# A change to a kernel

A Trainium2 kernel in Tile. Each change is traced through the code before it is run; then its result is given, and at the end why.

## The inputs

From the reference program:

~~~python
kernel_name = 'mk_prb_d1_jaxref_r8_3d8673'
~~~

The reference program's inputs, by name, type and shape:

~~~text
L0_attn_x: float32 [2, 1024, 256]
L0_attn_qkv_w: float32 [16, 48]
L0_attn_conv_w0: float32 [8, 1, 3, 3]
L0_attn_conv_b0: float32 [8]
L0_attn_conv_w1: float32 [8, 1, 3, 3]
L0_attn_conv_b1: float32 [8]
L0_attn_proj_w: float32 [16, 16]
L0_attn_proj_b: float32 [16]
L0_attn_ln_w: float32 [16]
L0_attn_ln_b: float32 [16]
L0_ffn_gate_weight: float32 [16, 256]
L0_ffn_e_score_correction_bias: float32 [16]
L0_ffn_gate_proj: float32 [16, 176, 256]
L0_ffn_up_proj: float32 [16, 176, 256]
L0_ffn_down_proj: float32 [16, 256, 176]
L0_ffn_shared_gate_w: float32 [352, 256]
L0_ffn_shared_up_w: float32 [352, 256]
L0_ffn_shared_down_w: float32 [256, 352]
~~~

## The kernel

This version passes the check below.

~~~python
from contextlib import ExitStack
import concourse.bass as bass
import concourse.tile as tile
from concourse import mybir
from concourse._compat import with_exitstack
from concourse.masks import make_identity
F32 = mybir.dt.float32
F16 = mybir.dt.float16
BF16 = mybir.dt.bfloat16
I32 = mybir.dt.int32
AF = mybir.ActivationFunctionType
ALU = mybir.AluOpType
AX = mybir.AxisListType
PE = mybir.EngineType.PE
DVE = mybir.EngineType.DVE
ACT = mybir.EngineType.Activation
PSUM = bass.MemoryType.PSUM
DRAM = bass.MemoryType.DRAM
P = 128
B, H, W = 2, 1024, 256
C = 16
HD = 8
WIN = 8
NW = 4
E, I = 16, 176
HI = I // 2
NG, PER = 4, 4
TOPG, TOPK = 2, 6
SCALE = 2.5
EPS = 1e-5
UNITS = E * I
NCH = 25
ROUTED = UNITS // P
NBLK = 4
TB = 512
ROWS = B * H
NTL = ROWS // P
ROW = W + E
NX = 32
EARLY = 4
KEYBITS = 13
@with_exitstack
def csw_block_moe(ctx: ExitStack, tc: tile.TileContext, x, qkv_w, conv_w0, conv_b0, conv_w1, conv_b1,
                  proj_w, proj_b, ln_w, ln_b, gate_w, e_bias, w1, w2, out):
    nc = tc.nc
    const = ctx.enter_context(tc.tile_pool(name="const", bufs=1))
    big = ctx.enter_context(tc.tile_pool(name="big", bufs=1))
    work = ctx.enter_context(tc.tile_pool(name="work", bufs=1))
    small = ctx.enter_context(tc.tile_pool(name="small", bufs=2))
    route = ctx.enter_context(tc.tile_pool(name="route", bufs=1))
    dram = ctx.enter_context(tc.tile_pool(name="dram", bufs=1, space=DRAM))
    ps_u = ctx.enter_context(tc.tile_pool(name="ps_u", bufs=3, space=PSUM))
    ps_t = ctx.enter_context(tc.tile_pool(name="ps_t", bufs=1, space=PSUM))
    ps_m = ctx.enter_context(tc.tile_pool(name="ps_m", bufs=2, space=PSUM))
    def by_hl(t):
        return t.rearrange("(p l) d -> p l d", l=16)
    x_rows = x.rearrange("b r d -> (b r) d")
    xx = big.tile([P, 16, ROW], F32, name="xx", tag="xx")
    for g in range(4):
        (nc.sync if g % 2 == 0 else nc.scalar).dma_start(out=xx[:, 4 * g : 4 * g + 4, 0:W],
                                                         in_=by_hl(x_rows)[:, 4 * g : 4 * g + 4, :])
    ident = const.tile([P, P], F32, name="ident")
    make_identity(nc, ident)
    eps = const.tile([P, 1], F32, name="eps")
    nc.vector.memset(eps, EPS)
    def table_of(function):
        t = small.tile([P, 1], F32, name="warm")
        nc.scalar.activation(t, eps, function)
    table_of(AF.Sqrt)
    gw = const.tile([P, 2, E], F32, name="gw")
    nc.sync.dma_start(out=gw, in_=gate_w.rearrange("(h p) e -> p h e", p=P))
    def spread(name, v):
        t = const.tile([P, v.shape[0]], F32, name=name)
        nc.gpsimd.dma_start(out=t, in_=v.partition_broadcast(P))
        return t
    ebias = spread("ebias", e_bias)
    def counted(name, pattern, mult, dtypes, base=0):
        n = pattern[-1][1]
        ints = small.tile([P, n], I32, name=name + "_i", tag=f"ints{n}")
        nc.gpsimd.iota(ints, pattern=pattern, base=base, channel_multiplier=mult)
        out_ = []
        for d in dtypes:
            t = const.tile([P, n], d, name=f"{name}_{len(out_)}")
            nc.vector.tensor_copy(t, ints)
            out_.append(t)
        return out_
    (row_h,) = counted("row", [[1, P]], 0, [F16])
    row_f, row_i = counted("srow", [[1, 16]], 0, [F32, F16])
    (part_no,) = counted("part", [[0, 1]], 1, [F32])
    one_f = const.tile([P, 1], F32, name="one_f")
    nc.vector.memset(one_f, 1.0)
    row_no, row_noh = counted("nat", [[1, 16]], 16, [F32, F16])
    ones = const.tile([P, P], BF16, name="ones")
    nc.vector.memset(ones, 1.0)
    again = const.tile([P, 16, 16], F32, name="again")
    nc.vector.memset(again, 1.0)
    nc.vector.memset(again[:, :, 0:1], 0.0)
    top = const.tile([P, E], I32, name="top")
    nc.vector.memset(top, 1 << (KEYBITS - 1))
    one_row = const.tile([1, P], F32, name="one_row")
    nc.vector.memset(one_row, 1.0)
    base_row = const.tile([1, 16], F32, name="base_row")
    for c in range(16):
        n = sum(P // 2 if k % 2 == 0 else P for k in range(c)) + (((16 - c) * P - 1) / 2 if c % 2 == 0 else 0)
        nc.gpsimd.memset(base_row[:, c : c + 1], n)
    less = const.tile([P, 2], BF16, name="less")
    nc.vector.memset(less[:, 0:1], -0.5)
    nc.vector.memset(less[:, 1:2], -1.0)
    w1s = big.tile([P, 2, 2, UNITS], F32, name="w1s")
    w2s = big.tile([HI, 2, E, W], F32, name="w2s")
    room = big.tile([P, 4096], F32, name="room", tag="oT")
    NS = NCH - ROUTED
    w1h = room[:, 0 : 4 * NS * P].rearrange("p (a h n) -> p a h n", a=2, h=2)
    w2h = room[:, 4 * NS * P : 4 * NS * P + NS * W].rearrange("p (m d) -> p m d", m=NS)
    hmr = room[:, 4 * NS * P + NS * W : 4 * NS * P + NS * W + 3 * TB].rearrange("p (m n) -> p m n", m=3)
    lower = room[:, 4096 - E * E :].rearrange("p (e f) -> p e f", e=E)
    nc.gpsimd.memset(lower, 1.0)
    nc.gpsimd.affine_select(out=lower, in_=lower, pattern=[[1, E], [-1, E]], compare_op=ALU.is_gt, fill=0.0,
                            base=0, channel_multiplier=0)
    w2_flat = w2.rearrange("m p d -> (m p) d")
    for m in range(NS):
        nc.sync.dma_start(out=w1h[:, :, :, P * m : P * m + P], in_=w1[ROUTED + m])
        nc.sync.dma_start(out=w2h[:, m], in_=w2[ROUTED + m])
    out_rows = out.rearrange("b r d -> (b r) d")
    nc.sync.dma_start(out=out_rows, in_=x_rows)
    for m in range(ROUTED):
        nc.sync.dma_start(out=w1s[:, :, :, P * m : P * m + P], in_=w1[m])
    for s in range(2):
        for q in range(4):
            nc.sync.dma_start(out=w2s[:, s, 4 * q : 4 * q + 4, :],
                              in_=w2_flat[0:UNITS].rearrange("(e s p) d -> s p e d", s=2, p=HI)[s, :, 4 * q : 4 * q + 4])
    lw = spread("lw", ln_w)
    lb = spread("lb", ln_b)
    pb = spread("pb", proj_b)
    qpT = const.tile([4 * C, C], F32, name="qpT")
    nc.gpsimd.dma_start(out=qpT[0 : 3 * C, :], in_=qkv_w.rearrange("i k -> k i"))
    nc.gpsimd.dma_start(out=qpT[3 * C : 4 * C, :], in_=proj_w.rearrange("i k -> k i"))
    wvT = const.tile([C, C], F32, name="wvT")
    nc.gpsimd.dma_start(out=wvT, in_=qkv_w.rearrange("i k -> k i")[2 * C : 3 * C, :])
    tp = const.tile([C, 5], F32, name="tp")
    nc.gpsimd.memset(tp, 0.0)
    taps0, taps1 = (w.rearrange("(c k) -> c k", k=9) for w in (conv_w0, conv_w1))
    nc.gpsimd.dma_start(out=tp[0:HD, 0:3], in_=taps0[:, 3:6])
    for col, k in ((1, 4), (3, 1), (4, 7)):
        nc.gpsimd.dma_start(out=tp[HD:C, col : col + 1], in_=taps1[:, k : k + 1])
    cbc = const.tile([C, 1], F32, name="cbc")
    nc.gpsimd.dma_start(out=cbc[0:HD, :], in_=conv_b0.unsqueeze(1))
    nc.gpsimd.dma_start(out=cbc[HD:C, :], in_=conv_b1.unsqueeze(1))
    band = const.tile([P, 3, 8], F32, name="band")
    nc.gpsimd.memset(band, 1.0)
    for d, shift in enumerate((0, 1, -1)):
        nc.gpsimd.affine_select(out=band[:, d, :], in_=band[:, d, :], pattern=[[-C, 8]], compare_op=ALU.is_ge,
                                fill=0.0, base=C * shift, channel_multiplier=1)
        nc.gpsimd.affine_select(out=band[:, d, :], in_=band[:, d, :], pattern=[[C, 8]], compare_op=ALU.is_ge,
                                fill=0.0, base=C - 1 - C * shift, channel_multiplier=-1)
    xw_d = dram.tile([ROWS, ROW], F32, name="xw_d")
    xnT = big.tile([P, 2, 16, P], F32, name="xnT")
    pl = ps_t.tile([P, 16, E], F32, tag="h", name="pl", padded_shape=[P, 32, E])
    def statistics(g):
        st = small.tile([P, 4, 6], F32, name="st")
        mv = small.tile([P, 4, 2], F32, name="mv")
        for l in range(4):
            nc.vector.bn_stats(out=st[:, l, :], in_=xx[:, 4 * g + l, 0:W])
        for l in range(4):
            nc.vector.bn_aggr(out=mv[:, l, :], in_=st[:, l, :])
        rs = small.tile([P, 4], F32, name="rs")
        nc.scalar.activation(rs, mv[:, :, 1], AF.Sqrt, bias=eps)
        return mv, rs
    def normalized(g, mv, rs):
        off = small.tile([P, 4], F32, name="off")
        nc.vector.reciprocal(rs, rs)
        nc.vector.scalar_tensor_tensor(off, mv[:, :, 0], -1.0, rs, op0=ALU.mult, op1=ALU.mult)
        rows = [xx[:, 4 * g + l, 0:W] for l in range(4)]
        for l in range(4):
            nc.scalar.activation(rows[l], rows[l], AF.Identity, bias=off[:, l : l + 1], scale=rs[:, l : l + 1])
        for h in range(2):
            pt = ps_m.tile([P, 4, P], F32, tag="m", name="pt")
            for l in range(4):
                nc.tensor.transpose(pt[:, l, :], rows[l][:, P * h : P * h + P], ident)
            to = xnT[:, h, 4 * g : 4 * g + 4, :]
            if h == 0:
                nc.scalar.copy(to, pt)
            else:
                nc.vector.tensor_copy(to, pt)
    def logits(g):
        plT = ps_t.tile([E, TB], F32, tag="y0", name="plT")
        for h in range(2):
            nc.tensor.matmul(plT, lhsT=gw[:, h, :], rhs=xnT[:, h, 4 * g : 4 * g + 4, :].rearrange("p l q -> p (l q)"),
                             start=(h == 0), stop=(h == 1))
        lT = work.tile([E, TB], F32, tag="xo", name="lT")
        nc.scalar.copy(lT, plT)
        for l in range(4):
            nc.tensor.transpose(pl[:, 4 * g + l, :], lT[:, P * l : P * l + P], ident[0:E, 0:E])
    def shared_steps():
        ysh = big.tile([P, 16, W], F32, name="ysh", tag="ysum")
        made, hms = {}, {}
        def products(k, m):
            pg = ps_u.tile([P, TB], F32, tag="u", name="pg")
            pu = ps_u.tile([P, TB], F32, tag="u", name="pu") if m % 2 else ps_t.tile([P, TB], F32, tag="y1", name="pu")
            for half, ps in ((0, pg), (1, pu)):
                for h in range(2):
                    nc.tensor.matmul(ps, lhsT=w1h[:, half, h, P * m : P * m + P],
                                     rhs=xnT[:, h, 4 * k : 4 * k + 4, :].rearrange("p l q -> p (l q)"), start=(h == 0),
                                     stop=(h == 1))
            made[k, m] = pg, pu
        def gated(k, m):
            pg, pu = made.pop((k, m))
            hm = hmr[:, m]
            nc.scalar.activation(hm, pg, AF.Silu)
            nc.vector.tensor_tensor(hm, hm, pu, ALU.mult)
            hms[k, m] = hm
        def down(k, c):
            py = ps_t.tile([P, W], F32, tag=("y0", "h")[c % 2], name="py", padded_shape=[P, TB])
            for m in range(3):
                nc.tensor.matmul(py, lhsT=hms[k, m][:, P * c : P * c + P], rhs=w2h[:, m], start=(m == 0), stop=(m == 2))
            nc.scalar.copy(ysh[:, 4 * k + c, :], py)
            if c == 3:
                nc.gpsimd.dma_start(out=by_hl(out_rows)[:, 4 * k : 4 * k + 4, :], in_=ysh[:, 4 * k : 4 * k + 4, :],
                                    accum_op=ALU.add)
        for k in range(NBLK):
            for m in range(2):
                yield 3.4
                products(k, m)
                if k:
                    gated(k, m)
            if k == 0:
                yield 0.1
                gated(k, 0)
                gated(k, 1)
            yield 3.4
            products(k, 2)
            gated(k, 2)
            for c in range(4):
                yield 1.3
                down(k, c)
        yield None
    share = shared_steps()
    spent = [0.0, next(share)]
    def meanwhile(until):
        while spent[1] is not None and spent[0] + spent[1] <= until:
            spent[0] += spent[1]
            spent[1] = next(share)
    held = statistics(0)
    for g in range(4):
        now, held = held, statistics(g + 1) if g < 3 else None
        normalized(g, *now)
        if g > 0:
            logits(g - 1)
        meanwhile((0, 3.4, 6.8, 6.8)[g])
    table_of(AF.Sigmoid)
    logits(3)
    full = [P, 16, E]
    tmp = work.tile([P, 8, 16, E], F32, tag="qk", name="tmp")
    sc, ch, above, level, nth, wt, t6, t7 = (tmp[:, n] for n in range(8))
    nc.scalar.activation(sc, pl, AF.Sigmoid)
    table_of(AF.Silu)
    nc.vector.tensor_tensor(ch, sc, ebias.unsqueeze(1).to_broadcast(full), ALU.add)
    meanwhile(9)
    chg = ch.rearrange("p c (g j) -> p (c g) j", j=PER)
    a0, a1, a2, a3 = (chg[:, :, j] for j in range(PER))
    tt = [t_.rearrange("p c e -> p (c e)")[:, 64 * n : 64 * n + 64] for t_ in (t6, t7) for n in range(4)]
    nc.vector.tensor_tensor(tt[0], a0, a1, ALU.max)
    nc.vector.tensor_tensor(tt[1], a0, a1, ALU.min)
    nc.vector.tensor_tensor(tt[2], a2, a3, ALU.max)
    nc.vector.tensor_tensor(tt[3], a2, a3, ALU.min)
    nc.vector.tensor_tensor(tt[4], tt[0], tt[2], ALU.max)
    nc.vector.tensor_tensor(tt[5], tt[0], tt[2], ALU.min)
    nc.vector.tensor_tensor(tt[1], tt[1], tt[3], ALU.max)
    nc.vector.tensor_tensor(tt[5], tt[5], tt[1], ALU.max)
    gs = tt[6].rearrange("p (c g) -> p c g", g=NG)
    nc.vector.tensor_tensor(gs.rearrange("p c g -> p (c g)"), tt[4], tt[5], ALU.add)
    meanwhile(12)
    gfull = [P, 16, NG, NG]
    gt = work.tile(gfull, F32, tag="v", name="gt")
    eq = work.tile(gfull, F32, tag="xo", name="eq")
    them, me = gs.unsqueeze(2).to_broadcast(gfull), gs.unsqueeze(3).to_broadcast(gfull)
    nc.vector.tensor_tensor(gt, them, me, ALU.is_gt)
    nc.vector.tensor_tensor(eq, them, me, ALU.is_equal)
    nc.vector.tensor_tensor(eq, eq, lower[:, 0:NG, 0:NG].unsqueeze(1).to_broadcast(gfull), ALU.mult)
    nc.vector.tensor_tensor(gt, gt, eq, ALU.add)
    grank = tt[7].rearrange("p (c g) -> p c g", g=NG)
    nc.vector.tensor_reduce(out=grank, in_=gt, axis=AX.X, op=ALU.add)
    nc.vector.tensor_scalar(grank, grank, float(TOPG), None, op0=ALU.is_lt)
    nc.vector.tensor_tensor(chg, chg, grank.rearrange("p c g -> p (c g)").unsqueeze(2).to_broadcast([P, 64, PER]),
                            ALU.mult)
    meanwhile(15)
    top8 = route.tile([P, 16, 8], F32, name="top8")
    for c in range(16):
        nc.vector.max(out=top8[:, c, :], in_=ch[:, c, :])
    sixth = top8[:, :, TOPK - 1 : TOPK].to_broadcast(full)
    need = route.tile([P, 16], F32, name="need")
    nc.vector.tensor_tensor(above, ch, sixth, ALU.is_gt)
    nc.vector.tensor_tensor(level, ch, sixth, ALU.is_equal)
    nc.vector.tensor_reduce(out=need, in_=above, axis=AX.X, op=ALU.add)
    nc.vector.tensor_scalar(need, need, -1.0, float(TOPK), op0=ALU.mult, op1=ALU.add)
    def scan(to, of):
        flat = [t.rearrange("p a b -> p (a b)") for t in (to, again, of)]
        nc.vector.tensor_tensor_scan(flat[0], flat[1], flat[2], 0.0, op0=ALU.mult, op1=ALU.add)
    meanwhile(19)
    scan(nth, level)
    nc.vector.tensor_tensor(nth, nth, need.unsqueeze(2).to_broadcast(full), ALU.is_le)
    nc.vector.tensor_tensor(nth, nth, level, ALU.mult)
    sel = above
    nc.vector.tensor_tensor(sel, sel, nth, ALU.add)
    meanwhile(22)
    ws = route.tile([P, 16], F32, name="ws")
    nc.vector.tensor_tensor(wt, sel, sc, ALU.mult)
    nc.vector.tensor_reduce(out=ws, in_=wt, axis=AX.X, op=ALU.add)
    nc.vector.tensor_scalar(ws, ws, 1e-20, None, op0=ALU.add)
    nc.vector.reciprocal(ws, ws)
    nc.vector.scalar_tensor_tensor(xx[:, :, W:ROW], wt, SCALE, ws.unsqueeze(2).to_broadcast(full), op0=ALU.mult,
                                   op1=ALU.mult)
    for g in range(4):
        nc.sync.dma_start(out=by_hl(xw_d)[:, 4 * g : 4 * g + 4, :], in_=xx[:, 4 * g : 4 * g + 4, :])
    meanwhile(25)
    nsel = route.tile([P, E], F32, name="nsel")
    nselb = route.tile([P, E], BF16, name="nselb")
    nc.vector.tensor_reduce(out=nsel, in_=sel.rearrange("p c e -> p e c"), axis=AX.X, op=ALU.add)
    nc.vector.tensor_copy(nselb, nsel)
    pn_ = ps_m.tile([P, E], F32, tag="m", name="pn_")
    nc.tensor.matmul(pn_, lhsT=ones, rhs=nselb, start=True, stop=True)
    count = route.tile([P, E], F32, name="count")
    nc.vector.tensor_copy(count, pn_)
    square = [P, E, E]
    them, me = count.unsqueeze(1).to_broadcast(square), count.unsqueeze(2).to_broadcast(square)
    nc.vector.tensor_tensor(t6, them, me, ALU.is_lt)
    nc.vector.tensor_tensor(t7, them, me, ALU.is_equal)
    nc.vector.tensor_tensor(t7, t7, lower, ALU.mult)
    nc.vector.tensor_tensor(t6, t6, t7, ALU.add)
    rank = route.tile([P, E], F32, name="rank")
    ranki = route.tile([P, 2, E], I32, name="ranki")
    bit = route.tile([P, E], F32, name="bit")
    nc.vector.tensor_reduce(out=rank, in_=t6, axis=AX.X, op=ALU.add)
    nc.vector.tensor_copy(ranki[:, 0], rank)
    nc.vector.tensor_tensor(ranki[:, 1], top, ranki[:, 0], ALU.logical_shift_right)
    nc.vector.tensor_copy(bit, ranki[:, 1])
    key = route.tile([P, 16], F32, name="key")
    nc.vector.tensor_tensor(t7, sel, bit.unsqueeze(1).to_broadcast(full), ALU.mult)
    nc.vector.tensor_reduce(out=key, in_=t7, axis=AX.X, op=ALU.add)
    nc.vector.scalar_tensor_tensor(key, key, float(ROWS), row_no, op0=ALU.mult, op1=ALU.add)
    kb = work.tile([P, 16, P], F32, tag="prod", name="kb")
    for q in (3, 2, 1, 0):
        pk = ps_m.tile([P, 4, P], F32, tag="m", name="pk")
        for l in range(4):
            c = 4 * q + l
            nc.tensor.transpose(pk[:, l, :], key[:, c : c + 1].to_broadcast([P, P]), ident)
        (nc.vector.tensor_copy if q % 2 else nc.scalar.copy)(kb[:, 4 * q : 4 * q + 4, :], pk)
    along = route.tile([P, 16], F32, name="along")
    down_ = ps_m.tile([P, 16], F32, tag="m", name="down_")
    nc.tensor.matmul(down_, lhsT=one_row, rhs=base_row, start=True, stop=False)
    for c in range(15, -1, -1):
        n = 16 - c
        later = kb[:, c:16, :].rearrange("p c q -> p (c q)")
        beats = work.tile([P, 16, P], BF16, tag="f1024", name="beats", bufs=3)
        to = beats[:, 0:n].rearrange("p c q -> p (c q)")
        if c % 2 == 0:
            nc.scalar.activation(to, later, AF.Sign, bias=key[:, c : c + 1], scale=-1.0, accum_out=along[:, c : c + 1])
        else:
            nc.vector.tensor_scalar(to, later, key[:, c : c + 1], None, op0=ALU.is_lt, op1=ALU.add,
                                    accum_out=along[:, c : c + 1])
        for k in range(1, n):
            nc.tensor.matmul(down_[:, c + k : c + k + 1], lhsT=beats[:, k, :], rhs=less[:, c % 2 : c % 2 + 1], start=False,
                             stop=(c == 0 and k == 15))
        meanwhile(32 + (15 - c) * 0.9)
    pos = route.tile([P, 8, 2], F32, name="pos")
    halves = [t.rearrange("p (n two) -> p n two", two=2) for t in (along, down_)]
    nc.vector.scalar_tensor_tensor(pos[:, :, 0], halves[0][:, :, 0], 0.5, halves[1][:, :, 0], op0=ALU.mult, op1=ALU.add)
    nc.vector.tensor_tensor(pos[:, :, 1], halves[0][:, :, 1], halves[1][:, :, 1], ALU.add)
    pos = pos.rearrange("p n two -> p (n two)")
    cut = route.tile([P, 3, 16], I32, name="cut")
    place = route.tile([P, 2, 16], F16, name="place")
    nc.vector.tensor_copy(cut[:, 2], pos)
    nc.vector.tensor_scalar(cut[:, 0], cut[:, 2], 7, None, op0=ALU.logical_shift_right)
    nc.vector.tensor_scalar(cut[:, 1], cut[:, 2], P - 1, None, op0=ALU.bitwise_and)
    nc.vector.tensor_copy(place, cut[:, 0:2])
    ohp = work.tile([P, 16, P], F16, tag="v", name="ohp")
    oht = work.tile([P, 2, 16, NTL], F16, tag="prod", name="oht")
    selh = route.tile([P, 16, E], F16, name="selh")
    nc.vector.tensor_copy(selh, sel)
    wide, flat = [P, 8, P], [P, 16, NTL]
    nc.vector.tensor_tensor(oht[:, 0], row_i.unsqueeze(1).to_broadcast(flat), place[:, 0].unsqueeze(2).to_broadcast(flat),
                            ALU.is_equal)
    nc.vector.tensor_tensor(oht[:, 1], oht[:, 0], row_noh.unsqueeze(2).to_broadcast(flat), ALU.mult)
    phas = ps_m.tile([NTL, E], F32, tag="m", name="phas")
    for c in range(16):
        nc.tensor.matmul(phas, lhsT=oht[:, 0, c, :], rhs=selh[:, c, :], start=(c == 0), stop=(c == 15))
    pof = ps_m.tile([P, NTL], F32, tag="m", name="pof")
    for n in range(2):
        nc.vector.tensor_tensor(ohp[:, 8 * n : 8 * n + 8], row_h.unsqueeze(1).to_broadcast(wide),
                                place[:, 1, 8 * n : 8 * n + 8].unsqueeze(2).to_broadcast(wide), ALU.is_equal)
        for c in range(8 * n, 8 * n + 8):
            nc.tensor.matmul(pof, lhsT=ohp[:, c, :], rhs=oht[:, 1, c, :], start=(c == 0), stop=(c == 15))
    of = route.tile([P, NTL], I32, name="of")
    nc.vector.tensor_copy(of, pof)
    square = [NTL, NTL, E]
    has = route.tile([NTL, E], F32, name="has")
    nth_t = route.tile([NTL, E], F32, name="nth_t")
    diag = work.tile(square, BF16, tag="hm", name="diag", bufs=3)
    first = work.tile([NTL, TOPK, E], F32, tag="hm", name="first", bufs=3)
    e6t = route.tile([NTL, TOPK], F32, name="e6t")
    diag6 = route.tile([NTL, NTL, TOPK], BF16, name="diag6")
    nc.vector.tensor_scalar(has, phas, 0.0, None, op0=ALU.is_gt)
    nc.vector.tensor_tensor_scan(nth_t, one_f[0:NTL].to_broadcast([NTL, E]), has, 0.0, op0=ALU.mult, op1=ALU.add)
    nc.vector.tensor_tensor(nth_t, nth_t, has, ALU.mult)
    per_tile = ident[0:NTL, 0:NTL].unsqueeze(2)
    nc.vector.tensor_tensor(first, nth_t.unsqueeze(1).to_broadcast([NTL, TOPK, E]),
                            row_f[0:NTL, 1 : TOPK + 1].unsqueeze(2).to_broadcast([NTL, TOPK, E]), ALU.is_equal)
    nc.vector.tensor_tensor(first, first, row_f[0:NTL].unsqueeze(1).to_broadcast([NTL, TOPK, E]), ALU.mult)
    nc.vector.tensor_reduce(out=e6t, in_=first, axis=AX.X, op=ALU.add)
    nc.vector.tensor_tensor(diag6, e6t.unsqueeze(1).to_broadcast([NTL, NTL, TOPK]),
                            per_tile.to_broadcast([NTL, NTL, TOPK]), ALU.mult)
    pe6 = ps_m.tile([1, NTL * TOPK], F32, tag="m", name="pe6")
    nc.tensor.matmul(pe6, lhsT=ones[0:NTL, 0:1], rhs=diag6.rearrange("p t k -> p (t k)"), start=True, stop=True)
    e6 = route.tile([1, NTL * TOPK], I32, name="e6")
    nc.vector.tensor_copy(e6, pe6)
    nc.vector.tensor_tensor(diag, nth_t.unsqueeze(1).to_broadcast(square), per_tile.to_broadcast(square), ALU.mult)
    pf = ps_m.tile([P, NTL, E], F32, tag="m", name="pf")
    nc.tensor.matmul(pf.rearrange("p t e -> p (t e)"), lhsT=ones[0:NTL, :], rhs=diag.rearrange("p t e -> p (t e)"),
                     start=True, stop=True)
    nth2 = nth
    nc.vector.tensor_copy(nth2, pf)
    meanwhile(54)
    NXM = NTL * (E - TOPK)
    xrow = route.tile([1, 3, NXM], I32, name="xrow")
    xflat = xrow.rearrange("p a n -> p (a n)")
    left = route.tile([1, 1], I32, name="left")
    def extras_listed():
        pair_i = work.tile([P, NTL, E], I32, tag="xd", name="pair_i", bufs=2)
        nc.gpsimd.iota(pair_i, pattern=[[E, NTL], [1, E]], base=1, channel_multiplier=0)
        pair_no, more, upto = t7, wt, above
        nc.vector.tensor_copy(pair_no, pair_i)
        nc.vector.tensor_scalar(more, nth2, float(TOPK), None, op0=ALU.is_gt)
        nc.vector.tensor_tensor_scan(upto.rearrange("p t e -> p (t e)"), one_f.to_broadcast([P, NTL * E]),
                                     more.rearrange("p t e -> p (t e)"), 0.0, op0=ALU.mult, op1=ALU.add)
        yield
        xnum = route.tile([P, 4], F32, name="xnum")
        nc.vector.tensor_scalar(xnum[:, 2:3], upto[:, NTL - 1, E - 1 : E], float(-NX), 0.0, op0=ALU.add, op1=ALU.max)
        nc.vector.tensor_copy(left, xnum[0:1, 2:3])
        nc.vector.tensor_tensor(upto, upto, more, ALU.mult)
        for q in range(2):
            nc.vector.tensor_scalar(xnum[:, 3:4], part_no, 1.0 + P * q, None, op0=ALU.add)
            nc.vector.tensor_scalar(more, upto, xnum[:, 3:4], None, op0=ALU.is_equal)
            nc.vector.tensor_tensor(more, more, pair_no, ALU.mult)
            nc.vector.tensor_reduce(out=xnum[:, q : q + 1], in_=more.rearrange("p t e -> p (t e)"), axis=AX.X, op=ALU.add)
        yield
        px = ps_m.tile([1, 2, P], F32, tag="m", name="px")
        for q in range(2):
            nc.tensor.matmul(px[:, q, :], lhsT=xnum[:, q : q + 1], rhs=ident, start=True, stop=True)
        pxf = px.rearrange("p q n -> p (q n)")[:, 0:NXM]
        nc.vector.tensor_copy(xrow[:, 0], pxf)
        nc.vector.tensor_scalar(xrow[:, 2], pxf, -1.0, 0.0, op0=ALU.add, op1=ALU.max)
        nc.vector.tensor_scalar(xrow[:, 1], xrow[:, 2], 4, None, op0=ALU.logical_shift_right)
        nc.vector.tensor_scalar(xrow[:, 2], xrow[:, 2], E - 1, None, op0=ALU.bitwise_and)
        yield
    def weights_prepared():
        qp8 = work.tile([4 * C, 8, C], F32, tag="xd", name="qp8", bufs=2)
        nc.vector.tensor_copy(qp8, qpT.unsqueeze(1).to_broadcast([4 * C, 8, C]))
        yield
        pqp = ps_m.tile([P, 4 * C], F32, tag="m", name="pqp")
        nc.tensor.transpose(pqp, qp8.rearrange("k t c -> k (t c)"), ident[0 : 4 * C, 0 : 4 * C])
        qprep = const.tile([P, 4 * C], F32, name="qprep")
        nc.vector.tensor_copy(qprep, pqp)
        yield
        qrep, prep = qprep[:, 0 : 3 * C], qprep[:, 3 * C : 4 * C]
        for s in range(3):
            nc.vector.tensor_tensor(wq[:, s], qrep[:, C * s : C * s + C].unsqueeze(1).to_broadcast([P, 8, C]),
                                    band[:, 0, :].unsqueeze(2).to_broadcast([P, 8, C]), ALU.mult)
        yield
        def centred(v):
            m = small.tile([P, 1], F32, tag="cm", name="cm")
            nc.vector.tensor_reduce(out=m, in_=v, axis=AX.X, op=ALU.add)
            nc.vector.tensor_scalar(m, m, 1.0 / C, None, op0=ALU.mult)
            nc.vector.tensor_scalar(v, v, m, None, op0=ALU.subtract)
        centred(prep)
        centred(pb)
        yield
        nc.vector.tensor_tensor(wp, prep.unsqueeze(1).to_broadcast([P, 8, C]),
                                band[:, 0, :].unsqueeze(2).to_broadcast([P, 8, C]), ALU.mult)
        rd = const.tile([C, 5, C], F32, name="rd")
        nc.vector.tensor_tensor(rd, prep[0:C, :].unsqueeze(1).to_broadcast([C, 5, C]),
                                tp.unsqueeze(2).to_broadcast([C, 5, C]), ALU.mult)
        wvr = work.tile([C, 2, 8, C], F32, tag="xd", name="wvr", bufs=2)
        nc.vector.tensor_copy(wvr[:, 0], wvT.unsqueeze(1).to_broadcast([C, 8, C]))
        nc.vector.tensor_copy(wvr[:, 1].rearrange("p t c -> p (t c)"), cbc.to_broadcast([C, P]))
        yield
        pm = ps_m.tile([P, 6, C], F32, tag="m", name="pm")
        nc.tensor.matmul(pm[:, 0:5, :].rearrange("p d c -> p (d c)"), lhsT=wvr[:, 0].rearrange("p t c -> p (t c)"),
                         rhs=rd.rearrange("p d c -> p (d c)"), start=True, stop=True)
        nc.tensor.matmul(pm[:, 5, :], lhsT=wvr[:, 1].rearrange("p t c -> p (t c)"), rhs=prep[0:C, :], start=True,
                         stop=True)
        nc.vector.tensor_tensor(pb, pb, pm[:, 5, :], ALU.add)
        mm = const.tile([P, 5, C], F32, name="mm")
        nc.vector.tensor_copy(mm, pm[:, 0:5, :])
        yield
        ppb = ps_m.tile([P, P], F32, tag="m", name="ppb")
        pb8 = work.tile([P, 8, C], F32, tag="xd", name="pb8", bufs=2)
        nc.vector.tensor_copy(pb8, pb.unsqueeze(1).to_broadcast([P, 8, C]))
        nc.tensor.transpose(ppb, pb8.rearrange("p t c -> p (t c)"), ident)
        nc.vector.tensor_copy(pbc, ppb[:, 0:1])
        yield
        part = work.tile([P, 2, 8, C], F32, tag="xd", name="part", bufs=2)
        def banded(to, tap, d):
            nc.vector.tensor_tensor(to, mm[:, tap, :].unsqueeze(1).to_broadcast([P, 8, C]),
                                    band[:, d, :].unsqueeze(2).to_broadcast([P, 8, C]), ALU.mult)
        banded(lp[:, 0], 1, 0)
        banded(part[:, 0], 0, 1)
        banded(part[:, 1], 2, 2)
        banded(lp[:, 1], 3, 0)
        banded(lp[:, 2], 4, 0)
        nc.vector.tensor_tensor(lp[:, 0], lp[:, 0], part[:, 0], ALU.add)
        nc.vector.tensor_tensor(lp[:, 0], lp[:, 0], part[:, 1], ALU.add)
        yield
    wq = const.tile([P, 3, 8, C], F32, name="wq")
    wp = const.tile([P, 8, C], F32, name="wp")
    lp = const.tile([P, 3, 8, C], F32, name="lp")
    pbc = const.tile([P, 1], F32, name="pbc")
    oT = big.tile([P, 4, 2, 4, P], F32, name="oT", tag="oT")
    def attention(b, h):
        steps = []
        qk = work.tile([P, 2, 2, 8, WIN, HD], F32, tag="qk", name=f"qk{b}{h}")
        v = work.tile([P, 2, 8, HD, WIN], F32, tag="v", name=f"v{b}{h}")
        s = work.tile([P, 16, WIN, WIN], F32, tag="f1024", name=f"s{b}{h}", bufs=3)
        o = work.tile([P, 16, WIN, HD], F32, tag="f1024", name=f"o{b}{h}", bufs=3)
        xo = work.tile([P, 8, 8, C], F32, tag="xo", name=f"xo{b}{h}")
        sums = small.tile([P, 16, WIN], F32, name=f"sums{b}{h}", tag="sums")
        rows = work.tile([P, 8, P], F32, tag="f1024", name=f"rows{b}{h}", bufs=3)
        full = [P, NW, WIN, WIN, HD]
        def gather():
            for i in range(2):
                nc.scalar.copy(rows[:, 4 * i : 4 * i + 4].rearrange("p i (w r) -> p i w r", r=4),
                               xnT[:, h, :, 64 * b : 64 * b + 64].rearrange("p (i r) (w u) -> p u i w r", r=4, u=2)[:, i])
        def project(i):
            pq = ps_m.tile([P, 3, 8, C], F32, tag="m", name="pq")
            nc.tensor.matmul(pq.rearrange("p s t c -> p (s t c)"), lhsT=rows[:, i],
                             rhs=wq.rearrange("p s t c -> p (s t c)"), start=True, stop=True)
            nc.scalar.copy(qk[:, :, 0, i], pq[:, 0:2, :, 0:HD])
            nc.scalar.copy(qk[:, :, 1, :, i], pq[:, 0:2, :, HD:C])
            nc.scalar.copy(v[:, 0, i], pq[:, 2, :, 0:HD].rearrange("p t c -> p c t"))
            nc.scalar.copy(v[:, 1, :, :, i], pq[:, 2, :, HD:C])
        held = {}
        def products(n):
            pr = work.tile([P, NW, WIN, WIN, HD], F32, tag="prod", name="pr")
            br, m = n // 8, n % 8
            q_, k_ = (qk[:, part, br, m : m + NW] for part in range(2))
            nc.vector.tensor_tensor(pr, q_.unsqueeze(3).to_broadcast(full), k_.unsqueeze(2).to_broadcast(full), ALU.mult)
            held[n] = pr
        def scores(n):
            nc.vector.tensor_reduce(out=s[:, n : n + NW], in_=held.pop(n), axis=AX.X, op=ALU.add)
        rows_s = s.rearrange("p n q k -> p (n q) k")
        def highest():
            top = small.tile([P, P], F32, tag="top", name="top")
            nc.vector.tensor_reduce(out=top, in_=rows_s, axis=AX.X, op=ALU.max)
            nc.vector.tensor_tensor(rows_s, rows_s, top.unsqueeze(2).to_broadcast([P, P, WIN]), ALU.subtract)
            nc.scalar.activation(rows_s, rows_s, AF.Exp, scale=HD**-0.5)
        def totals():
            nc.vector.tensor_reduce(out=sums.rearrange("p n q -> p (n q)"), in_=rows_s, axis=AX.X, op=ALU.add)
            nc.vector.reciprocal(sums, sums)
        def weighted(n):
            pr = work.tile([P, NW, WIN, HD, WIN], F32, tag="prod", name="pv")
            br, m = n // 8, n % 8
            nc.vector.tensor_tensor(pr, s[:, n : n + NW].unsqueeze(3).to_broadcast(full),
                                    v[:, br, m : m + NW].unsqueeze(2).to_broadcast(full), ALU.mult)
            held[n] = pr
        def values(n):
            nc.vector.tensor_reduce(out=o[:, n : n + NW], in_=held.pop(n), axis=AX.X, op=ALU.add)
        def divide():
            for br in range(2):
                to = xo[:, :, :, HD * br : HD * br + HD]
                if br:
                    to = to.rearrange("p i t c -> p t i c")
                nc.vector.tensor_tensor(to, o[:, 8 * br : 8 * br + 8],
                                        sums[:, 8 * br : 8 * br + 8, :].unsqueeze(3).to_broadcast([P, 8, WIN, HD]),
                                        ALU.mult)
        def transposed(i):
            po = ps_m.tile([P, 4, P], F32, tag="m", name="po")
            for j in range(4):
                nc.tensor.transpose(po[:, j, :], xo[:, i + j].rearrange("p t c -> p (t c)"), ident)
            to = oT.rearrange("p g h r (b w i) -> p g h b i w r", b=B, i=2)[:, :, h, b, i // 4]
            nc.scalar.copy(to, po.rearrange("p j (w r) -> p j w r", r=4))
        steps.append((512, gather))
        for i in range(8):
            steps.append((512, lambda i=i: project(i)))
        for n in range(0, 16, NW):
            steps.append((2048, lambda n=n: products(n)))
            steps.append((2048, lambda n=n: scores(n)))
        steps.append((2048, highest))
        for n in range(0, 16, NW):
            steps.append((2048, lambda n=n: weighted(n)))
            if n == 0:
                steps.append((2048, totals))
            steps.append((2048, lambda n=n: values(n)))
        steps.append((1024, divide))
        for i in (0, 4):
            steps.append((512, lambda i=i: transposed(i)))
        return steps
    def edges():
        xe = [work.tile([P, 2, 4, P], F32, tag=tag, name="xe") for tag in ("v", "xo")]
        for t in xe:
            nc.gpsimd.memset(t, 0.0)
        pairs = xnT.rearrange("p h l (q e) -> p l h q e", e=2)
        for h in range(2):
            above, below = (t[:, h].rearrange("p l (q e) -> p l q e", e=2) for t in xe)
            nc.vector.tensor_copy(above[:, :, :, 1], pairs[:, 12:16, h, :, 0])
            nc.vector.tensor_copy(below[:, :, :, 0], pairs[:, 0:4, h, :, 1])
        return xe
    def attended(g, h, xe, att):
        if h == 0:
            xr = work.tile([P, 4, W], F32, tag="f1024", name="xr", bufs=3)
            nc.sync.dma_start(out=xr, in_=by_hl(xw_d)[:, 4 * g : 4 * g + 4, 0:W])
            room_ = [work.tile([P, 2, TB], F32, tag="f1024", name=name, bufs=3) for name in ("a", "sq")]
            xrs[g] = [xr] + room_
        xr, a_, sq_ = xrs[g]
        pp = ps_m.tile([P, 4, P], F32, tag="m", name="pp")
        terms = [(lp[:, 0], xnT[:, h, 4 * g : 4 * g + 4, :]),
                 (lp[:, 1], xnT[:, h, 4 * g - 4 : 4 * g, :] if g > 0 else xe[0][:, h]),
                 (lp[:, 2], xnT[:, h, 4 * g + 4 : 4 * g + 8, :] if g < 3 else xe[1][:, h]),
                 (wp, oT[:, g, h])]
        for n, (l_, r_) in enumerate(terms):
            nc.tensor.matmul(pp.rearrange("p l q -> p (l q)"), lhsT=l_.rearrange("p t c -> p (t c)"),
                             rhs=r_.rearrange("p l q -> p (l q)"), start=(n == 0), stop=(n == len(terms) - 1))
        aT = a_[:, h].rearrange("p (l q) -> p l q", l=4)
        nc.scalar.activation(aT, pp, AF.Identity, bias=pbc)
        pa = ps_m.tile([P, 4, P], F32, tag="m", name="pa")
        for l in range(4):
            nc.tensor.transpose(pa[:, l, :], aT[:, l, :], ident)
        rows_a = pa.rearrange("p l (t c) -> p (l t) c", c=C)
        wide = [P, 32, C]
        sq, a = (t[:, h].rearrange("p (n c) -> p n c", c=C) for t in (sq_, a_))
        nc.scalar.activation(sq, rows_a, AF.Square)
        var = small.tile([P, 32], F32, tag="var", name="var")
        nc.vector.tensor_reduce(out=var, in_=sq, axis=AX.X, op=ALU.add)
        nc.scalar.activation(var, var, AF.Sqrt, bias=eps, scale=1.0 / C)
        nc.vector.reciprocal(var, var)
        nc.vector.tensor_tensor(a, rows_a, var.unsqueeze(2).to_broadcast(wide), ALU.mult)
        nc.vector.tensor_tensor(a, a, lw.unsqueeze(1).to_broadcast(wide), ALU.mult)
        nc.vector.tensor_tensor(a, a, lb.unsqueeze(1).to_broadcast(wide), ALU.add)
        for m in range(2):
            to = att[m].rearrange("p n (l d) -> p n l d", d=16)[:, :, 4 * g : 4 * g + 4, 8 * h : 8 * h + 8]
            one = a.rearrange("p (l t) c -> p c l t", t=8)[:, 8 * m : 8 * m + 8]
            two = xr.rearrange("p l (t c) -> p c l t", c=C)[:, 8 * m : 8 * m + 8, :, 8 * h : 8 * h + 8]
            nc.vector.tensor_tensor(to, one, two, ALU.add)
    xrs = {}
    xsT = big.tile([P, NTL, 2, P], F32, name="xsT", tag="xx")
    ysum = big.tile([P, NTL, W], F32, name="ysum", tag="ysum")
    nc.gpsimd.memset(ysum[:, EARLY:NTL, :], 0.0)
    wsrt = route.tile([P, 1 + NTL * E], F32, name="wsrt")
    nc.gpsimd.memset(wsrt[:, 0:1], 0.0)
    w6 = route.tile([P, NTL * TOPK], F32, name="w6")
    st_ = {}
    def sorted_tile(t):
        xg = work.tile([P, ROW], F32, tag="xg", name="xg", bufs=3)
        nc.gpsimd.indirect_dma_start(out=xg, out_offset=None, in_=xw_d[:, :],
                                     in_offset=bass.IndirectOffsetOnAxis(ap=of[:, t : t + 1], axis=0))
        px_ = ps_m.tile([P, 2, P], F32, tag="m", name="px_")
        for h in range(2):
            nc.tensor.transpose(px_[:, h, :], xg[:, P * h : P * h + P], ident)
        nc.scalar.copy(xsT[:, t], px_)
        w = wsrt[:, 1 + E * t : 1 + E * t + E]
        nc.vector.tensor_copy(w, xg[:, W:ROW])
        wf = small.tile([P, TOPK, E], F32, tag="wf", name="wf")
        nc.vector.tensor_tensor(wf, nth2[:, t].unsqueeze(1).to_broadcast([P, TOPK, E]),
                                row_f[:, 1 : TOPK + 1].unsqueeze(2).to_broadcast([P, TOPK, E]), ALU.is_equal)
        nc.vector.tensor_tensor(wf, wf, w.unsqueeze(1).to_broadcast([P, TOPK, E]), ALU.mult)
        nc.vector.tensor_reduce(out=w6[:, TOPK * t : TOPK * t + TOPK], in_=wf, axis=AX.X, op=ALU.add)
    def number(ap, engine, top_):
        return nc.values_load(ap, engines=[engine], min_val=0, max_val=top_,
                              skip_runtime_bounds_check_because="made from a count below it")
    def up(s, lhs, e, w):
        pu = ps_u.tile([P, 2, I], F32, tag="u", name="pr_u")
        for h in range(2):
            nc.tensor.matmul(pu, lhsT=lhs[:, h, :], rhs=w1s[:, :, h, bass.ds(e * I, I)], start=(h == 0), stop=(h == 1))
        sg = work.tile([P, I], F32, tag="sg", name="sg", bufs=2, padded_shape=[P, P + P])
        nc.scalar.activation(sg, pu[:, 0, :], AF.Silu)
        hm = work.tile([P, I], F32, tag="hm", name="hm", bufs=3)
        nc.vector.scalar_tensor_tensor(hm, sg, w, pu[:, 1, :], op0=ALU.mult, op1=ALU.mult)
        return hm
    def hidden(hm):
        ph = ps_t.tile([HI, 2, P], F32, tag="h", name="ph", padded_shape=[HI, 4, P])
        for s in range(2):
            nc.tensor.transpose(ph[:, s, :], hm[:, HI * s : HI * s + HI], ident)
        hT = work.tile([HI, 2, P], F32, tag="hT", name="hT", bufs=2)
        nc.scalar.copy(hT, ph)
        return hT
    def down(py, hT, e, start, stop):
        for s in range(2):
            nc.tensor.matmul(py, lhsT=hT[:, s, :], rhs=w2s[:, s].rearrange("p e d -> p (e d)")[:, bass.ds(e * W, W)],
                             start=start and s == 0, stop=stop and s == 1)
    def sum_tile(n):
        return ps_t.tile([P, W], F32, tag=f"y{n % 2}", name="pr_y", padded_shape=[P, TB])
    def picked(of_, t, name):
        to = work.tile([P, 2, P], F32, tag="xd", name=name, bufs=2)
        nc.scalar.copy(to.rearrange("p h q -> p (h q)"), of_.rearrange("p t h q -> p (t h q)")[:, bass.ds(t * W, W)])
        return to
    sums = {}
    def slots():
        def six_of(t):
            for k in range(TOPK):
                n = TOPK * t + k
                yield ("six", t, k), xsT[:, t], (lambda n=n: number(e6[0:1, n : n + 1], PE, E - 1)), w6[:, n : n + 1]
        for t in range(EARLY):
            yield from six_of(t)
        for n in range(NX):
            lhs = picked(xsT, number(xrow[0:1, 1, n : n + 1], ACT, NTL - 1), "xd")
            pair = number(xrow[0:1, 0, n : n + 1], DVE, NTL * E)
            yield ("extra", n, 0), lhs, (lambda n=n: number(xrow[0:1, 2, n : n + 1], PE, E - 1)), wsrt[:, bass.ds(pair, 1)]
        for t in range(EARLY, NTL):
            yield from six_of(t)
    def finished(what, hT, e):
        kind, n, k = what
        if kind == "six":
            if k == 0:
                sums[n] = sum_tile(n)
            down(sums[n], hT, e, k == 0, k == TOPK - 1)
            if k == TOPK - 1:
                py = sums.pop(n)
                if n < EARLY:
                    nc.scalar.copy(ysum[:, n, :], py)
                else:
                    nc.vector.tensor_tensor(ysum[:, n, :], ysum[:, n, :], py, ALU.add)
                done_tiles.append(n)
        else:
            py = sum_tile(n)
            down(py, hT, e, True, True)
            t = number(xrow[0:1, 1, n : n + 1], DVE, NTL - 1)
            to = ysum.rearrange("p t d -> p (t d)")[:, bass.ds(t * W, W)]
            nc.vector.tensor_tensor(to, to, py, ALU.add)
    done_tiles = []
    def added(t):
        nc.gpsimd.indirect_dma_start(out=out_rows,
                                     out_offset=bass.IndirectOffsetOnAxis(ap=of[:, t : t + 1], axis=0),
                                     in_=ysum[:, t, :], in_offset=None, compute_op=ALU.add)
    att = []
    def all_steps():
        for steps in (extras_listed(), weights_prepared()):
            for _ in steps:
                yield 1024, lambda: None
        yield from attention_steps()
    def attention_steps():
        for b in range(B):
            for h in range(2):
                yield from attention(b, h)
        xe = []
        yield 1024, lambda: xe.extend(edges())
        att.extend(work.tile([P, 8, W], F32, tag=tag, name="att") for tag in ("prod", "qk"))
        for g in range(4):
            for h in range(2):
                yield 3584, lambda: attended(g, h, xe, att)
    def attention_added(m, b):
        nc.gpsimd.dma_start(out=out[b, 512 * m : 512 * m + 512, :].rearrange("(c p) d -> p c d", p=64),
                            in_=att[m][64 * b : 64 * b + 64], accum_op=ALU.add)
    ALL = 4 * (16 * 2048 + 2 * 2048 + 1024 + 11 * 512) + 1024 + 8 * 3584 + 11 * 1024
    walk, walked, spread_over = all_steps(), 0, 112
    for t in range(NTL):
        sorted_tile(t)
        if t == 0:
            meanwhile(100)
    step = next(walk)
    pipe = []
    source = slots()
    nslots = NTL * TOPK + NX
    waiting = [lambda m=m, b=b: attention_added(m, b) for m in range(2) for b in range(B)]
    for i in range(nslots + 4):
        entry = next(source, None)
        if entry is not None:
            what, lhs, expert, w = entry
            e = expert()
            pipe.append([what, e, up(i, lhs, e, w)])
        else:
            pipe.append(None)
        if i >= 2 and pipe[i - 2] is not None:
            pipe[i - 2].append(hidden(pipe[i - 2][2]))
        if i >= 3 and pipe[i - 3] is not None:
            finished(pipe[i - 3][0], pipe[i - 3][3], pipe[i - 3][1])
        while step and walked * spread_over <= (i + 1) * ALL:
            step[1]()
            walked += step[0]
            step = next(walk, None)
        ready = [t for t in done_tiles if t >= EARLY or i >= EARLY * TOPK + NX + 4]
        for t in ready[:1]:
            added(t)
            done_tiles.remove(t)
        if not step and waiting and not ready:
            waiting.pop(0)()
    for t in done_tiles:
        added(t)
    for add in waiting:
        add()
    count_ = nc.values_load(left, min_val=0, max_val=NTL * (E - TOPK) - NX,
                            skip_runtime_bounds_check_because="a count of at most that")
    with tc.For_i(0, count_, 1) as n:
        at = n + NX
        t = number(xflat[0:1, bass.ds(at + NXM, 1)], ACT, NTL - 1)
        pair = number(xflat[0:1, bass.ds(at, 1)], DVE, NTL * E)
        e = number(xflat[0:1, bass.ds(at + 2 * NXM, 1)], PE, E - 1)
        hm = up(0, picked(xsT, t, "xl"), e, wsrt[:, bass.ds(pair, 1)])
        py = sum_tile(0)
        down(py, hidden(hm), e, True, True)
        ys = work.tile([P, W], F32, tag="sg", name="ys", bufs=2)
        to = small.tile([P, 1], I32, tag="to", name="to")
        nc.scalar.copy(ys, py)
        nc.scalar.copy(to, of[:, bass.ds(t, 1)])
        nc.gpsimd.indirect_dma_start(out=out_rows,
                                     out_offset=bass.IndirectOffsetOnAxis(ap=to[:, 0:1], axis=0), in_=ys,
                                     in_offset=None, compute_op=ALU.add)
def kernel(**inputs):
    import numpy as np
    import concourse.bacc as bacc
    from concourse.bass_utils import run_bass_kernel_spmd
    def given(name):
        return np.ascontiguousarray(inputs[name])
    def up_rows(routed, shared):
        w = np.concatenate([given(routed).reshape(-1, W), given(shared)], axis=0)
        w = np.concatenate([w, np.zeros((NCH * P - w.shape[0], W), w.dtype)], axis=0)
        return w.reshape(NCH, P, 2, P).transpose(0, 3, 2, 1)
    w1 = np.stack([up_rows("L0_ffn_gate_proj", "L0_ffn_shared_gate_w"),
                   up_rows("L0_ffn_up_proj", "L0_ffn_shared_up_w")], axis=2)
    w2 = np.concatenate([given("L0_ffn_down_proj").transpose(0, 2, 1).reshape(-1, W),
                         given("L0_ffn_shared_down_w").T], axis=0)
    w2 = np.concatenate([w2, np.zeros((NCH * P - w2.shape[0], W), w2.dtype)], axis=0).reshape(NCH, P, W)
    host = {
        "x": given("L0_attn_x"),
        "qkv_w": given("L0_attn_qkv_w"),
        "conv_w0": given("L0_attn_conv_w0").reshape(-1),
        "conv_b0": given("L0_attn_conv_b0"),
        "conv_w1": given("L0_attn_conv_w1").reshape(-1),
        "conv_b1": given("L0_attn_conv_b1"),
        "proj_w": given("L0_attn_proj_w"),
        "proj_b": given("L0_attn_proj_b"),
        "ln_w": given("L0_attn_ln_w"),
        "ln_b": given("L0_attn_ln_b"),
        "gate_w": given("L0_ffn_gate_weight").T,
        "e_bias": given("L0_ffn_e_score_correction_bias"),
        "w1": w1,
        "w2": w2,
    }
    nc = bacc.Bacc("TRN2", target_bir_lowering=False, num_devices=1)
    arrays, args = {}, []
    for name, a in host.items():
        a = np.ascontiguousarray(a)
        arrays[f"in_{name}_dram"] = a
        args.append(nc.dram_tensor(f"in_{name}_dram", a.shape, mybir.dt.from_np(a.dtype), kind="ExternalInput").ap())
    args.append(nc.dram_tensor("out_dram", (B, H, W), F32, kind="ExternalOutput").ap())
    with tile.TileContext(nc) as tc:
        csw_block_moe(tc, *args)
    r = run_bass_kernel_spmd(nc, [arrays], core_ids=[0])
    return r.results[0]["out_dram"]
~~~

## The check

Each version is built for the chip and then run in the instruction-level simulator with its race detector on. The run must end, and the outputs must be finite and agree with the reference within bounds. A version can fail by a data race, a semaphore race, a deadlock, NaN or inf, wrong values, a read of memory that it has not written, or a refusal by the build. The simulator fills memory that was never written with NaN and refuses most reads of bytes that still belong to an earlier tile. Tile gives a tile its slot at its first write; tiles of one tag take their slots in the order in which the code first writes them, while other ready work may be reordered; a deadlock over slots is found when the kernel is built.

## Change 1, to the kernel above

~~~diff
--- before.py
+++ after.py
@@ -59,14 +59,25 @@
     for g in range(4):
         (nc.sync if g % 2 == 0 else nc.scalar).dma_start(out=xx[:, 4 * g : 4 * g + 4, 0:W],
                                                          in_=by_hl(x_rows)[:, 4 * g : 4 * g + 4, :])
+    def numbers(name, pattern, mult):
+        n = pattern[-1][1]
+        ints = const.tile([P, n], I32, name=name)
+        nc.gpsimd.iota(ints, pattern=pattern, base=0, channel_multiplier=mult)
+        return ints
+    row_ints = numbers("row_ints", [[1, P]], 0)
+    nat_ints = numbers("nat_ints", [[1, 16]], 16)
+    def cast(ints, dtype, name):
+        t = const.tile(list(ints.shape), dtype, name=name)
+        nc.vector.tensor_copy(t, ints)
+        return t
     ident = const.tile([P, P], F32, name="ident")
     make_identity(nc, ident)
     eps = const.tile([P, 1], F32, name="eps")
     nc.vector.memset(eps, EPS)
-    def table_of(function):
+    def table_of(function, behind):
         t = small.tile([P, 1], F32, name="warm")
-        nc.scalar.activation(t, eps, function)
-    table_of(AF.Sqrt)
+        nc.scalar.activation(t, behind, function)
+    table_of(AF.Sqrt, eps)
     gw = const.tile([P, 2, E], F32, name="gw")
     nc.sync.dma_start(out=gw, in_=gate_w.rearrange("(h p) e -> p h e", p=P))
     def spread(name, v):
@@ -74,25 +85,11 @@
         nc.gpsimd.dma_start(out=t, in_=v.partition_broadcast(P))
         return t
     ebias = spread("ebias", e_bias)
-    def counted(name, pattern, mult, dtypes, base=0):
-        n = pattern[-1][1]
-        ints = small.tile([P, n], I32, name=name + "_i", tag=f"ints{n}")
-        nc.gpsimd.iota(ints, pattern=pattern, base=base, channel_multiplier=mult)
-        out_ = []
-        for d in dtypes:
-            t = const.tile([P, n], d, name=f"{name}_{len(out_)}")
-            nc.vector.tensor_copy(t, ints)
-            out_.append(t)
-        return out_
-    (row_h,) = counted("row", [[1, P]], 0, [F16])
-    row_f, row_i = counted("srow", [[1, 16]], 0, [F32, F16])
-    (part_no,) = counted("part", [[0, 1]], 1, [F32])
     one_f = const.tile([P, 1], F32, name="one_f")
     nc.vector.memset(one_f, 1.0)
-    row_no, row_noh = counted("nat", [[1, 16]], 16, [F32, F16])
     ones = const.tile([P, P], BF16, name="ones")
     nc.vector.memset(ones, 1.0)
-    again = const.tile([P, 16, 16], F32, name="again")
+    again = work.tile([P, 16, 16], F32, tag="f1024", name="again", bufs=3, padded_shape=[P, 64, 16])
     nc.vector.memset(again, 1.0)
     nc.vector.memset(again[:, :, 0:1], 0.0)
     top = const.tile([P, E], I32, name="top")
@@ -247,13 +244,19 @@
         if g > 0:
             logits(g - 1)
         meanwhile((0, 3.4, 6.8, 6.8)[g])
-    table_of(AF.Sigmoid)
+    table_of(AF.Sigmoid, xnT[:, 0, 15, P - 1 : P])
     logits(3)
+    row_h = cast(row_ints, F16, "row_h")
+    row_f = cast(row_ints[:, 0:16], F32, "row_f")
+    row_i = row_h[:, 0:16]
+    row_no, row_noh = cast(nat_ints, F32, "row_no"), cast(nat_ints, F16, "row_noh")
+    part_no = const.tile([P, 1], F32, name="part_no")
+    nc.vector.tensor_scalar(part_no, row_no[:, 0:1], 1.0 / 16, None, op0=ALU.mult)
     full = [P, 16, E]
     tmp = work.tile([P, 8, 16, E], F32, tag="qk", name="tmp")
     sc, ch, above, level, nth, wt, t6, t7 = (tmp[:, n] for n in range(8))
     nc.scalar.activation(sc, pl, AF.Sigmoid)
-    table_of(AF.Silu)
+    table_of(AF.Silu, sc[:, 0, 0:1])
     nc.vector.tensor_tensor(ch, sc, ebias.unsqueeze(1).to_broadcast(full), ALU.add)
     meanwhile(9)
     chg = ch.rearrange("p c (g j) -> p (c g) j", j=PER)
@@ -417,7 +420,7 @@
     pf = ps_m.tile([P, NTL, E], F32, tag="m", name="pf")
     nc.tensor.matmul(pf.rearrange("p t e -> p (t e)"), lhsT=ones[0:NTL, :], rhs=diag.rearrange("p t e -> p (t e)"),
                      start=True, stop=True)
-    nth2 = nth
+    nth2 = route.tile([P, NTL, E], F32, name="nth2")
     nc.vector.tensor_copy(nth2, pf)
     meanwhile(54)
     NXM = NTL * (E - TOPK)
@@ -750,16 +753,19 @@
                             in_=att[m][64 * b : 64 * b + 64], accum_op=ALU.add)
     ALL = 4 * (16 * 2048 + 2 * 2048 + 1024 + 11 * 512) + 1024 + 8 * 3584 + 11 * 1024
     walk, walked, spread_over = all_steps(), 0, 112
-    for t in range(NTL):
-        sorted_tile(t)
-        if t == 0:
-            meanwhile(100)
+    sorted_tile(0)
+    meanwhile(100)
+    sorted_tile(1)
+    tiles_sorted = 2
     step = next(walk)
     pipe = []
     source = slots()
     nslots = NTL * TOPK + NX
     waiting = [lambda m=m, b=b: attention_added(m, b) for m in range(2) for b in range(B)]
     for i in range(nslots + 4):
+        while tiles_sorted < NTL and 2 * (tiles_sorted - 2) <= 3 * (i - 1):
+            sorted_tile(tiles_sorted)
+            tiles_sorted += 1
         entry = next(source, None)
         if entry is not None:
             what, lhs, expert, w = entry
~~~

### Trace

1. The diff, hunk by hunk.
 - `numbers` adds const I32 tiles `row_ints` [128,128] and `nat_ints` [128,16]; `cast` is defined; `table_of` gains an operand `behind`.
 - `counted` and its five results go, with the `small` tags ints128, ints16 and ints1. `again` moves from const to `work` tag "f1024", bufs=3, padded to [P,64,16].
 - After `logits(3)`, `row_h`, `row_f`, `row_i`, `row_no`, `row_noh` and `part_no` are made. The Sigmoid warm-up reads `xnT[:, 0, 15, P - 1 : P]`; the Silu one reads `sc[:, 0, 0:1]`.
 - `nth2` becomes a route tile, no longer slice 4 of `tmp` (tag "qk").
 - `sorted_tile(2..15)` moves into the slot loop.

2. Index values. `row_ints` holds 0..127 in each partition. `row_h` is its F16 cast, exact. `row_i = row_h[:, 0:16]` holds 0..15 in F16, as the removed `srow` did, and `row_f` holds 0..15 in F32. `nat_ints` holds 16p + l with maximum 16*127+15 = 2047, exact in F16. `part_no` is 16p * 1/16 = p, exact for 0, 64 and 127. The values match the removed ones.

3. Is any of those names read before its new place? `row_no` is first read in making `part_no` and next in the `key` line, `row_h`, `row_i` and `row_noh` at `ohp`/`oht`, `row_f` at `first`, and `part_no` in `extras_listed`. All come after `logits(3)`. `counted` has no caller left. The iota output sits in bufs=1 const tiles with distinct names, so no later tile takes those bytes. The operands are SBUF on VectorE and GpSimd, which both may use.

4. Warm-ups. `xnT[:, 0, 15, P-1:P]` is [P,1]. For h = 0 and g = 3, `to = xnT[:, h, 4 * g : 4 * g + 4, :]` covers l = 12..15, and `nc.scalar.copy(to, pt)` writes it inside `normalized(3)`, before `table_of(AF.Sigmoid, ...)`. `sc` is written by the Sigmoid activation directly above the Silu warm-up. That pair is a same-engine read after write on ScalarE, which the Trainium skill warns is unsafe without a semaphore; the code is not in a critical section, so the tile tracking inserts the wait. The result `t` is never read. "warm" has two slots and three writers, and each tile ends at its single write.

5. `again` in "f1024". Its slot is 64*16*4 = 4096 B; `beats` is 16*128*2 = 4096 B and `s` 16*8*8*4 = 4096 B, so the tag does not grow. The padding is on the outer free dimension, so the steps stay 16 and 1 and `"p a b -> p (a b)"` gives 256 contiguous elements. Can it be displaced before its read? It is written first in the tag. Its only reader is `scan(nth, level)`. The next writers of the tag are the `beats` tiles from c = 15 down: c = 15 and c = 14 can take the two other slots, and c = 13 needs a release, either of `again` (after the scan) or of an earlier `beats`. The scan depends on nothing in "f1024" except `again`, so no cycle forms. All 256 elements are written by the two memsets.

6. `nth2`. It is [P,16,16] F32, the shape of `pf`, and `nc.vector.tensor_copy(nth2, pf)` writes all of it before any `sorted_tile` or `extras_listed`. Old slice `nth` is last used in forming `sel`. Does anything still expect the result in `tmp`? The printed readers are `more`, via `nc.vector.tensor_scalar(more, nth2, ...)`, and `wf`, via `nth2[:, t]`; both use the new name.

7. Does a delayed `sorted_tile` touch a slice of `tmp` after attention takes "qk"? It uses `xg`, `of`, `xw_d`, `ident`, `px_`, `xsT`, `wsrt`, `nth2`, `row_f`, `w6` and `wf`. None is in `tmp`. The last `tmp` readers are `t7`, `wt` and `above` in `extras_listed`, all issued before `attention(0, 0)` in `all_steps`. So the first `qk` write waits only for instructions that precede it.

8. The loop by hand, condition `2 * (tiles_sorted - 2) <= 3 * (i - 1)`.
 - i=0: 0 <= -3 is false.
 - i=1: 0 <= 0, tile 2; then 2 <= 0 is false.
 - i=2: 2 <= 3, tile 3.
 - i=3: 4 <= 6 and 6 <= 6, tiles 4 and 5.
 - i=5: 10 <= 12 and 12 <= 12, tiles 7 and 8, after tile 6 at i=4 (8 <= 9).
 - Last: tile 15 needs 26 <= 3(i-1), true at i=10 (27). Tiles 2..15 are each made once.

9. Readers against that. Slots i=0..5 use `xsT[:, 0]`, i=6..11 tile 1, i=12..17 tile 2, i=18..23 tile 3. Tiles 0 and 1 exist before the loop, tile 2 from i=1, tile 3 from i=2. `w6[:, n : n + 1]` comes from the same call.

10. The extras read dynamically: `picked(xsT, ...)` and `wsrt[:, bass.ds(pair, 1)]` may hit any tile. The generator is lazy, and the first extra is drawn at i=24, fourteen trips after tile 15. `pair` may be 0, and `wsrt[:, 0:1]` is zeroed by its memset. `xrow` is the other input: ALL = 4*43520 + 1024 + 28672 + 11264 = 215040, so each trip allows 1920 of `walked`. The three segments of `extras_listed`, 1024 each, run by the first trips, as `next(walk)` performs each. That is long before i=24.

11. Slots and cycles in the interleaving. `px_` takes a "m" slot (bufs=2) and frees it after one copy. "m" tiles from `project` and the extras are likewise freed by their own later copy or use. `xg` has 3 slots and is freed after its transposes and copy; `wf` has 2. `xsT` in tag "xx" is first written by `sorted_tile(0)`, still after the `xw_d` stores that end `xx`. `ysum` waits for `ysh`, whose last steps run in `meanwhile(100)`; those steps use "u", "y0", "y1", "h" and `room`, none held by a later-moved call. `sorted_tile(1)` and onward wait on nothing from the slots that in turn waits on them.

12. PSUM and ordering. The moved transposes write "m" tiles in banks of their own, while `up` writes "u". The writes to `xsT[:, t]` for t up to 15 overlap in time with TensorE reads of tiles 0 and 1, which are disjoint bytes. The gather reads `xw_d`, which nobody writes after routing.

13. Space. Const loses `again` (1024 B) and one 32 B F16 tile and gains 512 + 64 B; route gains 1024 B; small loses two slots each of 512, 64 and 32 B. The sum falls.

14. Forecast. The riskiest new access is the dynamic `picked(xsT, ...)` at i=24 together with `nth2` surviving attention's "qk" tiles. The first is closed by the `while` that finishes tile 15 at i=10, the second by `nth2 = route.tile(...)`. No fault follows from any step, so the change is expected to pass.

Verdict before the run: it passes the check (chance of passing: 92 in 100).

### Result

The version passed the check. It also gave the right result on a Trainium2 chip.

## Why change 1 passed

A near version deadlocked:

~~~text
DeadlockException: Deadlock detected!
Tile xg_1342 (needed by I-1345, InstDMACopy from kernel.py::655) is waiting for a slot of tag 'xg' (without tag= or offset=, a tile's tag is its name) of pool 'work' (bufs=3); all of that tag's slots are held by xg_1242, xg_1255, xg_1309.
Tile qk00_1179 (needed by I-1220, InstTensorCopy from kernel.py::539) is waiting for a slot of tag 'qk' of pool 'work' (bufs=1); all of that tag's slots are held by tmp_392.
Tile pq_1230 (needed by I-1231, InstMatmult from kernel.py::537) is waiting for a slot of tag 'm' of pool 'ps_m' (bufs=2); all of that tag's slots are held by pq_1218, pq_1224.
[cut]
~~~

From that version to this one:

~~~diff
--- before.py
+++ after.py
@@ -90,5 +90,5 @@
     ones = const.tile([P, P], BF16, name="ones")
     nc.vector.memset(ones, 1.0)
-    again = const.tile([P, 16, 16], F32, name="again")
+    again = work.tile([P, 16, 16], F32, tag="f1024", name="again", bufs=3, padded_shape=[P, 64, 16])
     nc.vector.memset(again, 1.0)
     nc.vector.memset(again[:, :, 0:1], 0.0)
@@ -421,5 +421,5 @@
     nc.tensor.matmul(pf.rearrange("p t e -> p (t e)"), lhsT=ones[0:NTL, :], rhs=diag.rearrange("p t e -> p (t e)"),
                      start=True, stop=True)
-    nth2 = nth
+    nth2 = route.tile([P, NTL, E], F32, name="nth2")
     nc.vector.tensor_copy(nth2, pf)
     meanwhile(54)
~~~

The weakest place is `sorted_tile(2..15)`, now spread over the slot loop while attention starts. Each call reads `nth2[:, t]`. Each trip allows 215040/112 = 1920 of `walked`. The eleven preparatory steps total 11264, so `gather` comes at i=5 and `project(0)`, the first writer of `qk00`, at i=6. By then the loop has made tiles up to 9; tiles 10 to 15 come at i=7 to i=10.

In the near version `nth2 = nth` is a slice of `tmp`, the single holder of tag `qk`. Those later `wf` reads hold `tmp`, and the message shows `qk00_1179` waiting for `tmp_392`. It also shows `pq_1230` waiting on `pq_1218` and `pq_1224`, whose copies write `qk00`, and `xg_1342` waiting on three `xg` tiles. Likely those await `px_` slots of tag `m`, which closes the circle; the message cuts off before any `px_`.

`nth2 = route.tile(...)` takes those reads off `tmp`, whose last readers are then in `extras_listed`. The rule, from the code and the message: a tile with a pending reader keeps its slot, and a one-slot tag must not need its next tile before that reader if the reader in turn waits on work behind that next tile. Moving `again` likely only pays for the 1024 B of `nth2`; not run.

The trace in hindsight. The forecast was right. Steps 6 and 7 decided it: they name the `wf` read of `nth2[:, t]`, list what a delayed `sorted_tile` touches, and place the last `tmp` readers in `extras_listed` before attention. Step 14 then ranks `nth2` against tag `qk` among the riskiest places. The trace does not count where `project(0)` falls (i=6), so it never shows that tiles 10 to 15 come later. Step 1 miscounts: the removed calls of `counted` gave six results, not five; nothing rests on it, since step 3 names all six. The pass settles for the build the doubts over `again` in "f1024" and over the interleaved slots in step 11, and that space suffices in step 13.

To carry over. When calls are moved later in the issue order, list every tile they read and check that none is a slice of a tile in a one-slot tag whose next tile is first written before the last moved call, where that call in turn waits on work behind the next tile.
